# A change to a kernel

A Trainium2 kernel in Tile for eight cores. Each change is traced through the code before it is run; then its result is given, and at the end why.

## The inputs

From the reference program:

~~~python
kernel_name = 'mk_adj_preln_d2_adj_512_a17071'
~~~

The reference program's inputs, by name, type and shape, before any split over the cores:

~~~text
x: bfloat16 [32, 512, 512]
adj: bfloat16 [512, 512]
L0_gnn_Wq: bfloat16 [512, 512]
L0_gnn_bq: bfloat16 [512]
L0_gnn_Wk: bfloat16 [512, 512]
L0_gnn_bk: bfloat16 [512]
L0_gnn_Wv: bfloat16 [512, 512]
L0_gnn_bv: bfloat16 [512]
L1_gnn_weight: bfloat16 [512, 512]
L1_gnn_bias: bfloat16 [512]
~~~

## The kernel

This version passes the check below.

~~~python
from concourse import mybir
import concourse.bass as bass
from concourse import replica_groups as rg
from concourse.masks import make_identity
ACT = mybir.ActivationFunctionType
ALU = mybir.AluOpType
F32 = mybir.dt.float32
BF16 = mybir.dt.bfloat16
NB = 4
T = 4
D = 512
H = 8
HD = 64
VW = HD + 1
EPS = 1e-5
def input_shard_spec():
    return {"x": (("core_a", "core_b", "hbm"), None, None)}
def kernel(tc, ins, outs):
    nc = tc.nc
    out = outs[0]
    x = ins["x"]
    from contextlib import ExitStack
    with ExitStack() as st:
        const = st.enter_context(tc.tile_pool(name="const", bufs=1))
        work = st.enter_context(tc.tile_pool(name="work", bufs=2))
        small = st.enter_context(tc.tile_pool(name="small", bufs=4))
        psS = st.enter_context(tc.tile_pool(name="psS", bufs=2, space=bass.MemoryType.PSUM))
        psV = st.enter_context(tc.tile_pool(name="psV", bufs=1, space=bass.MemoryType.PSUM))
        psG = st.enter_context(tc.tile_pool(name="psG", bufs=3, space=bass.MemoryType.PSUM))
        xs = [const.tile([128, T, D], BF16, name=f"x{b}") for b in range(NB)]
        xv = [x[b].rearrange("(p i) d -> p i d", p=128) for b in range(NB)]
        wq = const.tile([128, 4, D], BF16, name="wq")
        wk = const.tile([128, 4, D], BF16, name="wk")
        wv = const.tile([128, 4, D], BF16, name="wv")
        wl = const.tile([128, 4, D], BF16, name="wl")
        adj = const.tile([128, T, D], BF16, name="adj")
        bqk = const.tile([128, 2, 4], BF16, name="bqk")
        bv = const.tile([128, D], BF16, name="bv")
        bl = const.tile([128, D], BF16, name="bl")
        wview = lambda k: ins[k].rearrange("(c p) o -> p c o", p=128)
        for i in range(T):
            eng = nc.sync if i % 2 == 0 else nc.scalar
            eng.dma_start(out=xs[0][:, i, :], in_=xv[0][:, i, :])
        nc.sync.dma_start(out=wq[:], in_=wview("L0_gnn_Wq"))
        nc.scalar.dma_start(out=wk[:], in_=wview("L0_gnn_Wk"))
        with nc.allow_non_contiguous_dma("per-partition biases"):
            nc.sync.dma_start(out=bqk[:, 0, :], in_=ins["L0_gnn_bq"].rearrange("(c p) -> p c", p=128))
            nc.sync.dma_start(out=bqk[:, 1, :], in_=ins["L0_gnn_bk"].rearrange("(c p) -> p c", p=128))
        nc.sync.dma_start(out=adj[:], in_=ins["adj"].rearrange("(p i) m -> p i m", p=128))
        nc.sync.dma_start(out=wv[:], in_=wview("L0_gnn_Wv"))
        nc.sync.dma_start(out=bv[:], in_=ins["L0_gnn_bv"][:].partition_broadcast(128))
        nc.sync.dma_start(out=xs[1][:], in_=xv[1])
        nc.sync.dma_start(out=wl[:], in_=wview("L1_gnn_weight"))
        nc.sync.dma_start(out=bl[:], in_=ins["L1_gnn_bias"][:].partition_broadcast(128))
        nc.sync.dma_start(out=xs[2][:], in_=xv[2])
        nc.sync.dma_start(out=xs[3][:], in_=xv[3])
        ident = const.tile([128, 128], BF16, name="ident")
        make_identity(nc, ident[:])
        mhalf = const.tile([128, 4], F32, name="mhalf")
        nc.gpsimd.memset(mhalf[:], -0.5)
        vaug = [const.tile([128, T, H, VW], BF16, name=f"vaug{k}") for k in range(2)]
        for k in range(2):
            nc.gpsimd.memset(vaug[k][:, :, :, HD:VW], 1.0)
        adjT = const.tile([128, T, D], BF16, name="adjT")
        maskT = const.tile([128, T, D], BF16, name="maskT")
        dis = const.tile([128, T], F32, name="dis")
        rcp_all = const.tile([128, NB, T, H], F32, name="rcp_all")
        def stats(src, i, mv):
            st6 = small.tile([128, 6], F32, name="st6", bufs=8)
            nc.vector.bn_stats(st6[:], src[:, i, :])
            nc.vector.bn_aggr(mv[:, i, :], st6[:])
        def rsqrt(mv, rstd, sl):
            ve = small.tile([128, T], F32, name="ve")
            n = sl.stop - sl.start
            nc.vector.tensor_scalar(ve[:, 0:n], mv[:, sl, 1], EPS, None, op0=ALU.add)
            nc.gpsimd.tensor_tensor(rstd[:, sl], ve[:, 0:n], mhalf[:, 0:n], op=ALU.pow)
        hTs, QTs, KTs, x2s = {}, {}, {}, {}
        xns, ln1s = {}, {}
        def ln1_stats(b, i):
            if i == 0:
                ln1s[b] = (small.tile([128, T, 2], F32, name="mv1"), small.tile([128, T], F32, name="rstd1"))
                xns[b] = work.tile([128, T, D], BF16, name="xn")
            stats(xs[b], i, ln1s[b][0])
        def ln1_rsqrt(b, i0, i1):
            rsqrt(*ln1s[b], slice(i0, i1))
        def ln1_apply(b, i):
            mv, rstd = ln1s[b]
            nc.vector.tensor_scalar(xns[b][:, i, :], xs[b][:, i, :], mv[:, i, 0:1], rstd[:, i:i + 1],
                                    op0=ALU.subtract, op1=ALU.mult)
        def transp(b, half):
            if half == 0:
                hTs[b] = work.tile([128, 4, D], BF16, name="hT")
            ps = psG.tile([128, 2, D], BF16, name="psg")
            for c in range(2):
                for i in range(T):
                    dt = 2 * half + c
                    nc.tensor.transpose(ps[:, c, i * 128:(i + 1) * 128], xns[b][:, i, dt * 128:(dt + 1) * 128], ident[:])
            nc.scalar.activation(hTs[b][:, 2 * half:2 * half + 2, :], ps[:], ACT.Relu)
        def proj_qk(b, p, which):
            dst = QTs if which == 0 else KTs
            if p == 0:
                dst[b] = work.tile([128, 4, D], BF16, name="QT" if which == 0 else "KT")
            w = wq if which == 0 else wk
            ps = psG.tile([128, D], F32, name="psg")
            for c in range(4):
                nc.tensor.matmul(ps[:], w[:, c, p * 128:(p + 1) * 128], hTs[b][:, c, :], start=c == 0, stop=c == 3)
            if which == 0 or p % 2 == 0:
                nc.scalar.activation(dst[b][:, p, :], ps[:], ACT.Identity, bias=bqk[:, which, p:p + 1])
            else:
                nc.vector.tensor_scalar(dst[b][:, p, :], ps[:], bqk[:, 1, p:p + 1], None, op0=ALU.add)
        def proj_v(b, j):
            ps = psG.tile([128, D], F32, name="psg")
            for c in range(4):
                nc.tensor.matmul(ps[:], hTs[b][:, c, j * 128:(j + 1) * 128], wv[:, c, :], start=c == 0, stop=c == 3)
            nc.scalar.copy(vaug[b % 2][:, j, :, 0:HD], ps[:].rearrange("p (h d) -> p h d", h=H))
        ws = {}
        def scores(b, p, g):
            if g == 0:
                ws[b, p] = work.tile([128, T, 2, D], BF16, name="w")
            w = ws[b, p]
            tiles = []
            for jj in range(2):
                j = 2 * g + jj
                ps = psS.tile([128, 2, D], F32, name="pss")
                for hh in range(2):
                    r = slice(64 * hh, 64 * hh + 64)
                    nc.tensor.matmul(ps[:, hh, :], KTs[b][r, p, j * 128:(j + 1) * 128], QTs[b][r, p, :], start=True, stop=True)
                tiles.append((j, ps))
            for j, ps in tiles:
                nc.scalar.activation(w[:, j, :, :], ps[:], ACT.Exp, scale=0.125)
                nc.vector.tensor_tensor(w[:, j, :, :], w[:, j, :, :],
                                        maskT[:, j, :].unsqueeze(1).to_broadcast([128, 2, D]), op=ALU.mult)
        def attend(b, p, half):
            if p == 0 and half == 0:
                x2s[b] = work.tile([128, T, D], BF16, name="x2", bufs=3)
            w = ws[b, p]
            ps = psV.tile([128, 2, 2, VW], F32, name="psv")
            for ii in range(2):
                i = 2 * half + ii
                for hh in range(2):
                    for j in range(T):
                        nc.tensor.matmul(ps[:, ii, hh, :], w[:, j, hh, i * 128:(i + 1) * 128],
                                         vaug[b % 2][:, j, 2 * p + hh, :], start=j == 0, stop=j == T - 1)
            rc = rcp_all[:, b, 2 * half:2 * half + 2, 2 * p:2 * p + 2]
            nc.vector.reciprocal(rc, ps[:, :, :, HD])
            o = x2s[b][:, 2 * half:2 * half + 2, p * 128:(p + 1) * 128].rearrange("p i (h d) -> p i h d", h=2)
            nc.vector.tensor_tensor(o, ps[:, :, :, 0:HD], rc.unsqueeze(3).to_broadcast([128, 2, 2, HD]), op=ALU.mult)
        xb1s, h2s, aTs = {}, {}, {}
        def resid1(b):
            xb1 = work.tile([128, T, D], BF16, name="xb1")
            nc.vector.tensor_tensor(xb1[:], xs[b][:], bv[:].unsqueeze(1).to_broadcast([128, T, D]), op=ALU.add)
            xb1s[b] = xb1
        ln2s = {}
        def ln2_stats(b, i):
            if i == 0:
                ln2s[b] = (small.tile([128, T, 2], F32, name="mv2"), small.tile([128, T], F32, name="rstd2"),
                           small.tile([128, T], F32, name="nmr"))
                h2s[b] = work.tile([128, T, D], BF16, name="h2")
            x2 = x2s[b]
            nc.vector.tensor_tensor(x2[:, i, :], x2[:, i, :], xb1s[b][:, i, :], op=ALU.add)
            stats(x2, i, ln2s[b][0])
        def ln2_rsqrt(b, i0, i1):
            rsqrt(ln2s[b][0], ln2s[b][1], slice(i0, i1))
        def ln2_apply(b, i0, i1):
            mv, rstd, nmr = ln2s[b]
            sl = slice(i0, i1)
            nc.vector.scalar_tensor_tensor(nmr[:, sl], mv[:, sl, 0], -1.0, rstd[:, sl], op0=ALU.mult, op1=ALU.mult)
            for i in range(i0, i1):
                nc.scalar.activation(h2s[b][:, i, :], x2s[b][:, i, :], ACT.Relu, bias=nmr[:, i:i + 1], scale=rstd[:, i:i + 1])
        def ln2_bias(b):
            nc.vector.tensor_tensor(x2s[b][:], x2s[b][:], bl[:].unsqueeze(1).to_broadcast([128, T, D]), op=ALU.add)
        def agg(b, c):
            if c == 0:
                aTs[b] = work.tile([128, 4, D], BF16, name="aT")
            ps = psG.tile([128, D], F32, name="psg")
            for m in range(T):
                nc.tensor.matmul(ps[:], h2s[b][:, m, c * 128:(c + 1) * 128], adjT[:, m, :], start=m == 0, stop=m == T - 1)
            nc.scalar.copy(aTs[b][:, c, :], ps[:])
        def agg_cols(b, i):
            if i == 0:
                aTs[b] = work.tile([128, 4, D], BF16, name="aT")
            ps = psG.tile([128, 4, 128], F32, name="psg")
            for c in range(4):
                for m in range(T):
                    nc.tensor.matmul(ps[:, c, :], h2s[b][:, m, c * 128:(c + 1) * 128], adjT[:, m, i * 128:(i + 1) * 128],
                                     start=m == 0, stop=m == T - 1)
            nc.scalar.copy(aTs[b][:, :, i * 128:(i + 1) * 128], ps[:])
        outs_sb = {}
        def outp(b, i):
            if i == 0:
                outs_sb[b] = work.tile([128, T, D], BF16, name="osb", bufs=2)
            ps = psG.tile([128, D], F32, name="psg")
            for c in range(4):
                nc.tensor.matmul(ps[:], aTs[b][:, c, i * 128:(i + 1) * 128], wl[:, c, :], start=c == 0, stop=c == 3)
            nc.vector.scalar_tensor_tensor(outs_sb[b][:, i, :], ps[:], dis[:, i:i + 1], x2s[b][:, i, :],
                                           op0=ALU.mult, op1=ALU.add)
        ov = out.rearrange("(r b) (p i) d -> b p r i d", r=8, p=128)
        recv_pool = st.enter_context(tc.tile_pool(name="recv", bufs=1))
        dram_pool = st.enter_context(tc.tile_pool(name="recvd", bufs=1, space=bass.MemoryType.DRAM))
        last = recv_pool.tile([128, 7, T, D], BF16, name="last")
        early = [dram_pool.tile([7, 128, T * D], BF16, name=f"early{b}") for b in range(NB - 1)]
        CH = 4
        cc = st.enter_context(tc.collective(replica_groups=[list(range(8))], sems=NB - 1 + CH,
                                            shared_outs=[last[:]] + [e[:] for e in early]))
        def send(b, piece=None):
            osb = outs_sb[b]
            if piece is None:
                sl = slice(0, T)
                sem = cc.sems[b]
            else:
                sl = slice(piece * T // CH, (piece + 1) * T // CH)
                sem = cc.sems[NB - 1 + piece]
            nc.sync.dma_start(out=ov[b][:, 0, sl, :], in_=osb[:, sl, :])
            for arm in tc.SwitchCoreId([mybir.EngineType.Pool, mybir.EngineType.SP], n=128):
                base = arm.logical - arm.logical % 8
                phys = [rg.logical_to_physical_core_id(base + r, arm.node_id_4) for r in range(8)]
                r = arm.logical % 8
                if r:
                    to = rg.CoreAddress.from_physical(phys[0])
                    mask = rg.get_dma_mask_from_physical(phys[r], phys[0])
                    if piece is None:
                        dst = early[b][r - 1]
                        src = osb[:].rearrange("p i d -> p (i d)")
                    else:
                        dst, src = last[:, r - 1, sl, :], osb[:, sl, :]
                    cc.remote_dma(dst, src, remote_sem=sem, pid=to.pnc, routing_id=to.rid, dma_engine_mask=mask)
                else:
                    total = sum(bin(rg.get_dma_mask_from_physical(phys[q], phys[0])).count("1") for q in range(1, 8))
                    got = early[b][:] if piece is None else last[:]
                    if b == 0:
                        cc.wait_entry_barrier(synchronizes=[got])
                    cc.wait_inc(sem, total, acquire=[got])
                    if piece is None:
                        dst = out.rearrange("(r b) (p i) d -> b r p (i d)", r=8, p=128)[b][1:8]
                        nc.sync.dma_start(out=dst, in_=got)
                    else:
                        nc.sync.dma_start(out=ov[b][:, 1:8, sl, :], in_=last[:, :, sl, :])
        deg = small.tile([128, T], F32, name="deg")
        pos = small.tile([128, T], F32, name="pos")
        def adj_transp(half):
            ps = psG.tile([128, 2, D], BF16, name="psg")
            cols = adj[:].rearrange("p i (q j) -> p i q j", j=T)
            for c in range(2):
                j = 2 * half + c
                for i in range(T):
                    nc.tensor.transpose(ps[:, c, i * 128:(i + 1) * 128], cols[:, i, :, j], ident[:])
            sl = slice(2 * half, 2 * half + 2)
            nc.scalar.copy(adjT[:, sl, :], ps[:])
            nc.vector.tensor_scalar(maskT[:, sl, :], adjT[:, sl, :], 0.0, None, op0=ALU.not_equal)
        def degrees():
            nc.vector.tensor_reduce(deg[:], adj[:], axis=mybir.AxisListType.X, op=ALU.add)
            nc.vector.tensor_scalar(pos[:], deg[:], 0.0, None, op0=ALU.is_gt)
            nc.vector.tensor_scalar(deg[:], deg[:], 1e-30, None, op0=ALU.max)
            nc.gpsimd.tensor_tensor(dis[:], deg[:], mhalf[:], op=ALU.pow)
        def adj_scale():
            nc.vector.tensor_tensor(dis[:], dis[:], pos[:], op=ALU.mult)
            for j in range(T):
                nc.vector.tensor_scalar(adjT[:, j, :], adjT[:, j, :], dis[:, j:j + 1], None, op0=ALU.mult)
        def p_pieces(b):
            qk = lambda p: [lambda: proj_qk(b, p, 0), lambda: proj_qk(b, p, 1)]
            r = [lambda: transp(b, 0), lambda: transp(b, 1)] + qk(0)
            r += [lambda j=j: proj_v(b, j) for j in range(T)]
            return r + qk(1) + qk(2) + qk(3)
        def l_pieces(b):
            r = [lambda c=c: agg(b, c) for c in range(4)]
            return r + [lambda i=i: outp(b, i) for i in range(3)] + [lambda: (outp(b, 3), send(b))]
        def v_pieces(b):
            v = {s: [] for s in range(8)}
            if b == 0:
                v[0] += [lambda i=i: ln1_stats(1, i) for i in range(2)]
                v[1] += [lambda i=i: ln1_stats(1, i) for i in range(2, T)] + [lambda: ln1_rsqrt(1, 0, T)]
                v[2] += [degrees]
                v[3] += [lambda i=i: ln1_apply(1, i) for i in range(T)]
                v[4] += [adj_scale]
            else:
                v[0] += [lambda i=i: ln2_stats(b - 1, i) for i in range(T)] + [lambda: ln2_rsqrt(b - 1, 0, T)]
                v[1] += [lambda: ln2_apply(b - 1, 0, T)]
                v[2] += [lambda: ln2_bias(b - 1)]
            if b + 2 < NB:
                for i in range(T):
                    v[3 + i] += [lambda i=i: ln1_stats(b + 2, i)]
                v[6] += [lambda: ln1_rsqrt(b + 2, 0, T)]
                v[7] += [lambda i=i: ln1_apply(b + 2, i) for i in range(T)]
            v[5] += [lambda: resid1(b)]
            return v
        ET = mybir.EngineType
        with tc.manual_schedule(engines={ET.PE, ET.DVE, ET.Activation, ET.Pool, ET.SP}):
            for i in range(3):
                ln1_stats(0, i)
                ln1_rsqrt(0, i, i + 1)
            ln1_apply(0, 0)
            ln1_stats(0, 3)
            ln1_rsqrt(0, 3, 4)
            for i in range(1, T):
                ln1_apply(0, i)
            first = p_pieces(0)
            for f in first[:4]:
                f()
            adj_transp(0)
            adj_transp(1)
            for b in range(NB):
                P = p_pieces(b + 1) if b + 1 < NB else []
                L = l_pieces(b - 1) if b > 0 else []
                late = []
                if b == 0:
                    own = first[4:]
                    plan = [own[0:2], own[2:6], own[6:8], own[8:10], P[0:4], P[4:7], P[7:10], P[10:14]]
                elif b < NB - 1:
                    plan = [P[0:3], P[3:6], P[6:8] + L[0:1], L[1:4], L[4:7], L[7:8] + P[8:10], P[10:12], P[12:14]]
                else:
                    late = L[6:8]
                    plan = [[], [], L[0:1], L[1:2], L[2:3], L[3:4], L[4:5], L[5:6]]
                V = v_pieces(b)
                for s in range(8):
                    p, g = s // 2, s % 2
                    scores(b, p, g)
                    for f in plan[s][:2]:
                        f()
                    if s >= 2:
                        attend(b, (s - 2) // 2, s % 2)
                    for f in plan[s][2:]:
                        f()
                    for f in V[s]:
                        f()
                if b < NB - 1:
                    for half in range(2):
                        attend(b, 3, half)
            for half in range(2):
                b = NB - 1
                attend(b, 3, half)
                for i in range(2 * half, 2 * half + 2):
                    ln2_stats(b, i)
                ln2_rsqrt(b, 2 * half, 2 * half + 2)
            for f in late:
                f()
            for half in range(2):
                ln2_apply(b, 2 * half, 2 * half + 2)
            ln2_bias(b)
            agg_cols(b, 0)
            for i in range(1, T):
                agg_cols(b, i)
                outp(b, i - 1)
                send(b, i - 1)
            outp(b, T - 1)
            send(b, T - 1)
~~~

## The check

Each version is built for the chip and then run in the instruction-level simulator with its race detector on. The run must end, and the outputs must be finite and agree with the reference within bounds. A version can fail by a data race, a semaphore race, a deadlock, NaN or inf, wrong values, a read of memory that it has not written, or a refusal by the build. The simulator fills memory that was never written with NaN and refuses most reads of bytes that still belong to an earlier tile. Tile gives a tile its slot at its first write; tiles of one tag take their slots in the order in which the code first writes them, while other ready work may be reordered; a deadlock over slots is found when the kernel is built.

## Change 1, to the kernel above

~~~diff
--- before.py
+++ after.py
@@ -128,6 +128,9 @@
                 tiles.append((j, ps))
             for j, ps in tiles:
                 nc.scalar.activation(w[:, j, :, :], ps[:], ACT.Exp, scale=0.125)
+        def masks(b, p, g):
+            w = ws[b, p]
+            for j in range(2 * g, 2 * g + 2):
                 nc.vector.tensor_tensor(w[:, j, :, :], w[:, j, :, :],
                                         maskT[:, j, :].unsqueeze(1).to_broadcast([128, 2, D]), op=ALU.mult)
         def attend(b, p, half):
@@ -148,7 +151,7 @@
         xb1s, h2s, aTs = {}, {}, {}
         def resid1(b):
             xb1 = work.tile([128, T, D], BF16, name="xb1")
-            nc.vector.tensor_tensor(xb1[:], xs[b][:], bv[:].unsqueeze(1).to_broadcast([128, T, D]), op=ALU.add)
+            nc.gpsimd.tensor_tensor(xb1[:], xs[b][:], bv[:].unsqueeze(1).to_broadcast([128, T, D]), op=ALU.add)
             xb1s[b] = xb1
         ln2s = {}
         def ln2_stats(b, i):
@@ -168,7 +171,7 @@
             for i in range(i0, i1):
                 nc.scalar.activation(h2s[b][:, i, :], x2s[b][:, i, :], ACT.Relu, bias=nmr[:, i:i + 1], scale=rstd[:, i:i + 1])
         def ln2_bias(b):
-            nc.vector.tensor_tensor(x2s[b][:], x2s[b][:], bl[:].unsqueeze(1).to_broadcast([128, T, D]), op=ALU.add)
+            nc.gpsimd.tensor_tensor(x2s[b][:], x2s[b][:], bl[:].unsqueeze(1).to_broadcast([128, T, D]), op=ALU.add)
         def agg(b, c):
             if c == 0:
                 aTs[b] = work.tile([128, 4, D], BF16, name="aT")
@@ -258,9 +261,11 @@
                 nc.vector.tensor_scalar(adjT[:, j, :], adjT[:, j, :], dis[:, j:j + 1], None, op0=ALU.mult)
         def p_pieces(b):
             qk = lambda p: [lambda: proj_qk(b, p, 0), lambda: proj_qk(b, p, 1)]
-            r = [lambda: transp(b, 0), lambda: transp(b, 1)] + qk(0)
-            r += [lambda j=j: proj_v(b, j) for j in range(T)]
-            return r + qk(1) + qk(2) + qk(3)
+            tr = [lambda: transp(b, 0), lambda: transp(b, 1)]
+            v = [lambda j=j: proj_v(b, j) for j in range(T)]
+            if b == 0:
+                return tr + qk(0) + v + qk(1) + qk(2) + qk(3)
+            return tr + qk(0) + qk(1) + v + qk(2) + qk(3)
         def l_pieces(b):
             r = [lambda c=c: agg(b, c) for c in range(4)]
             return r + [lambda i=i: outp(b, i) for i in range(3)] + [lambda: (outp(b, 3), send(b))]
@@ -269,18 +274,19 @@
             if b == 0:
                 v[0] += [lambda i=i: ln1_stats(1, i) for i in range(2)]
                 v[1] += [lambda i=i: ln1_stats(1, i) for i in range(2, T)] + [lambda: ln1_rsqrt(1, 0, T)]
-                v[2] += [degrees]
-                v[3] += [lambda i=i: ln1_apply(1, i) for i in range(T)]
-                v[4] += [adj_scale]
+                v[2] += [lambda i=i: ln1_apply(1, i) for i in range(T)]
+                v[3] += [degrees]
+                v[6] += [adj_scale]
             else:
-                v[0] += [lambda i=i: ln2_stats(b - 1, i) for i in range(T)] + [lambda: ln2_rsqrt(b - 1, 0, T)]
-                v[1] += [lambda: ln2_apply(b - 1, 0, T)]
-                v[2] += [lambda: ln2_bias(b - 1)]
+                v[1] += [lambda i=i: ln2_stats(b - 1, i) for i in range(2)] + [lambda: ln2_rsqrt(b - 1, 0, 2)]
+                v[2] += [lambda i=i: ln2_stats(b - 1, i) for i in range(2, T)] + [lambda: ln2_rsqrt(b - 1, 2, T)]
+                v[2] += [lambda: ln2_apply(b - 1, 0, 2)]
+                v[3] += [lambda: ln2_apply(b - 1, 2, T), lambda: ln2_bias(b - 1)]
             if b + 2 < NB:
-                for i in range(T):
-                    v[3 + i] += [lambda i=i: ln1_stats(b + 2, i)]
-                v[6] += [lambda: ln1_rsqrt(b + 2, 0, T)]
-                v[7] += [lambda i=i: ln1_apply(b + 2, i) for i in range(T)]
+                v[4] += [lambda i=i: ln1_stats(b + 2, i) for i in range(2)]
+                v[5] += [lambda i=i: ln1_stats(b + 2, i) for i in range(2, T)] + [lambda: ln1_rsqrt(b + 2, 0, T)]
+                v[6] += [lambda i=i: ln1_apply(b + 2, i) for i in range(2)]
+                v[7] += [lambda i=i: ln1_apply(b + 2, i) for i in range(2, T)]
             v[5] += [lambda: resid1(b)]
             return v
         ET = mybir.EngineType
@@ -298,41 +304,41 @@
                 f()
             adj_transp(0)
             adj_transp(1)
+            lag = []
             for b in range(NB):
                 P = p_pieces(b + 1) if b + 1 < NB else []
                 L = l_pieces(b - 1) if b > 0 else []
                 late = []
                 if b == 0:
-                    own = first[4:]
-                    plan = [own[0:2], own[2:6], own[6:8], own[8:10], P[0:4], P[4:7], P[7:10], P[10:14]]
+                    q = first[4:] + P
+                    plan = [q[3 * s:3 * s + 3] for s in range(8)]
                 elif b < NB - 1:
-                    plan = [P[0:3], P[3:6], P[6:8] + L[0:1], L[1:4], L[4:7], L[7:8] + P[8:10], P[10:12], P[12:14]]
+                    plan = [P[0:3], P[3:6], P[6:9], P[9:12], P[12:13] + L[0:2], P[13:14] + L[2:4], L[4:6], L[6:8]]
                 else:
-                    late = L[6:8]
-                    plan = [[], [], L[0:1], L[1:2], L[2:3], L[3:4], L[4:5], L[5:6]]
+                    plan = [[], [], [], [None, None] + L[0:1], L[1:3], L[3:5], L[5:6], L[6:7]]
+                    late = L[7:8]
                 V = v_pieces(b)
                 for s in range(8):
                     p, g = s // 2, s % 2
                     scores(b, p, g)
                     for f in plan[s][:2]:
+                        f and f()
+                    for f in V[s]:
                         f()
-                    if s >= 2:
-                        attend(b, (s - 2) // 2, s % 2)
+                    masks(b, p, g)
                     for f in plan[s][2:]:
                         f()
-                    for f in V[s]:
-                        f()
-                if b < NB - 1:
-                    for half in range(2):
-                        attend(b, 3, half)
+                    lag.append((b, p, g))
+                    if len(lag) > 2:
+                        attend(*lag.pop(0))
+            for f in late:
+                f()
             for half in range(2):
                 b = NB - 1
                 attend(b, 3, half)
                 for i in range(2 * half, 2 * half + 2):
                     ln2_stats(b, i)
                 ln2_rsqrt(b, 2 * half, 2 * half + 2)
-            for f in late:
-                f()
             for half in range(2):
                 ln2_apply(b, 2 * half, 2 * half + 2)
             ln2_bias(b)
~~~

### Trace

1. Hunks in order.
- `scores` loses its DVE multiply. New `masks(b, p, g)` does it in place on `ws[b, p]` (tag "w", 2 slots) for j in 2g..2g+1.
- `resid1` moves from DVE to Pool: `xb1` (2 slots), `xs[b]`, `bv`.
- `ln2_bias` moves from DVE to Pool: `x2s[b]` (3 slots), `bl`.
- `p_pieces`: for b > 0, `qk(1)` precedes the four `proj_v` (psG, QT, KT, `vaug[b % 2]`).
- `v_pieces`: `degrees` to V[3], `adj_scale` to V[6], batch 1 apply to V[2]; layer-norm 2 split by halves over V[1..3]; layer-norm 1 of b+2 over V[4..7].
- Main loop: new plans, V before `masks`, attends carried by `lag`, `late` holds only L[7] and runs before the final attends.

2. Are the plan counts complete? `p_pieces` gives 2+2+4+6 = 14 entries. In batch 0, `q = first[4:] + P` has 10+14 = 24, and `q[3 * s:3 * s + 3]` over eight trips uses all. In batches 1 and 2 P goes as 3,3,3,3,1,1 = 14 and L as 2,2,2,2 = 8. In batch 3 L goes as 1,2,2,1,1, leaving L[7] in `late`. The `None` entries sit only in positions 0 and 1 of plan[3], where `f and f()` skips them; L[0] is position 2 and called plainly. Nothing is dropped or called twice.

3. Are Q and K ready for each score in batch 0? `first[:4]` makes p=0. q[4], q[5] make p=1 in s=1; `scores(0,1,0)` is at s=2. q[6], q[7] make p=2 in s=2, needed at s=4. q[8] in s=2 and q[9] in s=3 make p=3, needed at s=6. Batch 1's q[12]..q[14] run at s=4, and its last, q[23], at s=7. For b=1, P[12] and P[13] (p=3 of batch 2) run at s=4 and s=5. All precede their readers in code order.

4. Are transposed inputs ready? q[10], `transp(1,0)`, runs at s=3; `ln1_apply(1, i)` runs in V[2], with stats in V[0] and V[1]. For batch 2, `xns[2]` gets slices 0,1 in V[6] and 2,3 in V[7] of batch 0; P[0] and P[1] read it at s=0 of batch 1. Batch 3 follows the same way from batch 1's V. Slot for xn(2): xn(0)'s last reader is `first[1]`, long before V[6].

5. Does `lag` run attends correctly? Trips s=0, 1 of batch 0 only append. At s=2, three entries, so `attend(0,0,0)` runs. At b=1 s=0 it is `attend(0,3,0)`, at s=1 `attend(0,3,1)`, at s=2 `attend(1,0,0)`. After batch 3 the list still holds (3,3,0) and (3,3,1); the final loop calls exactly these through `attend(b, 3, half)`. An attend on (b,p,0) reads all four j: the masks for g=1 run at step 2p+1 and the attend at 2p+2. No unmasked weight is read.

6. Could the w slots deadlock, since all five engines follow a manual order? Number steps k = 8b+2p. `scores(b,p,0)` takes a slot at k and needs the tile of two pairs earlier freed. That tile's last reader is its half 1, appended at k-3 and popped at k-1, also across batches. The release precedes the claim by one step.

7. `vaug` is one physical pair, so carried attends matter. In batch 1, `proj_v(2, j)` overwrites `vaug[0]`, still read by `attend(0,3,1)` at s=1. With the new order `proj_v` is P[6..9]: s=2 and s=3. The overwrite is after the last read. Batch 2 likewise with `vaug[1]`. In batch 0, `proj_v(1, j)` (q[16..19], s=5 and 6) writes `vaug[1]`, which no earlier attend reads. Its own readers start at b=1 s=2. This also explains the piece reorder.

8. Layer-norm 2 against late attends. `attend(b-1,3,0)` closes step 0; V[1] then touches only slices 0,1, which that half completed for p=3. `attend(b-1,3,1)` closes step 1; V[2] takes slices 2,3. Does the in-place add on slices 0,1 collide with the second half's write? That half writes `2 * half:2 * half + 2`, slices 2,3. No overlap. `ln2_apply(…,0,2)` follows its stats and Pool rsqrt, `(2,T)` comes in V[3], and the bias last. `agg` starts at s=4 in batches 1 and 2, and in batch 3 at s=3 after V[3]. The h2 is whole.

9. Pool operands. Both adds are SBUF bf16 with SBUF outputs. The Trainium skill states that GpSimd cannot touch PSUM; neither add has such an operand, and the broadcast is a zero step in the free dimension. Each Q7 core reads its own partitions. The Trainium skill warns about a preceding Pool write by another core, and no partition crossing occurs here. DVE wrote `x2`, ACT read it, Pool rewrites it, DVE reads it in `outp`: Tile tracks all of these accesses. `xb1` is written at V[5] of b and first read at V[1] of b+1, or in the final loop for b=3.

10. Does Pool's wait for remote data on core 0 form a cycle? `send(0)` now stands at b=1 s=7, `send(1)` at b=2 s=7, `send(2)` in `late`. Other cores' sends depend on their own compute and the entry barrier only. Core 0's later Pool adds and rsqrts merely wait. Semaphore indices and the order of sends are unaltered.

11. Remaining slots. QT(2) starts at b=1 s=0; QT(0)'s last score is b=0 s=7. xb1(b) at V[5] needs xb1(b-2), last read at V[2] of b-1. x2(3), claimed at b=3 s=2, needs x2(0), last read by `outp(0,3)` at b=1 s=7. h2(2) at b=3 V[2] needs h2(0), read by `agg(0,3)` at b=1 s=5. aT(2) and osb(2) in batch 3 need batch 0's, whose use ends with `send(0)`. psG and psV tiles are evacuated in the piece that writes them; psS still takes two and drains two per `scores`. "ve" has four slots, each read by the very next Pool call of `rsqrt`.

12. `adj_scale` at V[6] of batch 0: `dis` comes from V[3], maskT was made earlier from unscaled adjT, and `agg` first reads adjT at b=1 s=4. `late` before the final attends: `outp(2,3)` reads `x2s[2]` after its bias in V[3], with aT(2) complete at b=3 s=5. Closed.

13. No fault was found. The riskiest access is the overwrite of `vaug[b % 2]` while attends lag into the next batch, closed by `return tr + qk(0) + qk(1) + v + qk(2) + qk(3)` with plan[2] = `P[6:9]`. The remaining doubt is the unseen collective and switch lowering beside longer Pool work. The forecast is a pass.

Verdict before the run: it passes the check (chance of passing: 90 in 100).

### Result

The version passed the check.

## Why change 1 passed

A near version read memory that it had not written, or went out of bounds:

~~~text
concourse.bass_interp.WorkerFailure: Worker process crashed during simulation: 1 (exit code 1), 3 (exit code 1), 5 (exit code 1), 6 (exit code 1), 7 (exit code 1), 8 (exit code 1)
Worker 1 raised RuntimeError: Attempt to read data for sbuf tensor h2_1873 (id: 122) accessed memory that's potentially conflicting with
- h2_750 (line 161, id: 75)
(The other workers' errors are in this exception's `raised`, and on stderr.)
~~~

From that version to this one:

~~~diff
--- before.py
+++ after.py
@@ -316,5 +316,5 @@
                     plan = [P[0:3], P[3:6], P[6:9], P[9:12], P[12:13] + L[0:2], P[13:14] + L[2:4], L[4:6], L[6:8]]
                 else:
-                    plan = [[], [], [], L[0:1], L[1:3], L[3:5], L[5:6], L[6:7]]
+                    plan = [[], [], [], [None, None] + L[0:1], L[1:3], L[3:5], L[5:6], L[6:7]]
                     late = L[7:8]
                 V = v_pieces(b)
@@ -323,5 +323,5 @@
                     scores(b, p, g)
                     for f in plan[s][:2]:
-                        f()
+                        f and f()
                     for f in V[s]:
                         f()
~~~

The place most easily broken is batch 3, step 3. `plan[s][:2]` runs before `V[s]`, and `plan[s][2:]` after it. V[3] holds `ln2_apply(b - 1, 2, T)`, which writes slices 2 and 3 of `h2s[2]`. L[0] is `agg(2, 0)`, whose loop `for m in range(T)` reads all four slices. The line `[None, None] + L[0:1]` puts L[0] in position 2, after V[3] and `masks`; `f and f()` skips the padding.

The near version had `L[0:1]` there, so `agg(2, 0)` stood before V[3]. V[2] had written only slices 0 and 1. Tag "h2" has two slots, so batch 2's tile takes batch 0's place. The message fits: a read of `h2_1873`, likely batch 2's, met bytes still counted as `h2_750`, likely batch 0's. It does not name the batches.

The rule comes from the code and the message: a read placed ahead of the write it needs has no earlier write to depend on, so no wait protects it. Batches 1 and 2 are safe without padding, since L[0] comes in step 4, after V[3] of step 3. What the near version would give on a chip was not run.

The trace in hindsight. The forecast was right. Step 8 decided it: "in batch 3 at s=3 after V[3]", together with step 2, which placed L[0] at position 2. The near version differs in exactly that. Step 13 ranked the `vaug` overwrite as riskiest; that order does hold, but the near failure lay in h2.

Step 10 is false in "Core 0's later Pool adds and rsqrts merely wait": by default `cc.wait_inc` executes nothing and holds no engine, and later accesses to `got` wait. Its words "and the entry barrier only" guess at lowering that is not printed. The pass settles, in the simulator, the doubt about the collective beside longer Pool work. The slot and piece counts recount correctly.

To carry over. When a reordering splits a tile's writes over steps, check for each reader of the whole tile whether it sits before or after the last partial write within the same step, in every batch's plan.
